# A change to a kernel

A Trainium2 kernel in raw Bass. Each change is traced through the code before it is run; then its result is given, and at the end why.

## The inputs

From the reference program:

~~~python
kernel_name = 'mk_xattn_ffn_d2_seqx_r4_0bff32'
~~~

The reference program's inputs, by name, type and shape:

~~~text
x: float32 [8, 512, 256]
ctx_2048: float32 [8, 1024, 512]
mask_BxS2_ik0: int32 [8, 1024]
L0_xattn_Wq: float32 [256, 1024]
L0_xattn_Wkv: float32 [512, 2048]
L0_xattn_null_kv: float32 [2, 64]
L0_xattn_Wout: float32 [1024, 256]
L0_xattn_ln_scale: float32 [256]
L0_xattn_ln_bias: float32 [256]
L0_ffn_w_gate: float32 [1024, 256]
L0_ffn_w_up: float32 [1024, 256]
L0_ffn_w_down: float32 [256, 1024]
L1_xattn_b: float32 [1]
L1_ffn_w1: float32 [256, 1024]
L1_ffn_b1: float32 [1024]
L1_ffn_w2: float32 [1024, 256]
L1_ffn_b2: float32 [256]
~~~

## The kernel

This version passes the check below. Parts that the changes do not touch are left out, as marked.

~~~python
from contextlib import ExitStack
import numpy as np
import concourse.bass as bass
from concourse import mybir
from concourse.alu_op_type import AluOpType as ALU
F32 = mybir.dt.float32
F32R = mybir.dt.float32r
BF16 = mybir.dt.bfloat16
I32 = mybir.dt.int32
ACT = mybir.ActivationFunctionType
AX_X = mybir.AxisListType.X
P = 128
D = 256
DC = D // P
S = 512
QT = S // P
M = 1024
MT = M // P
C = 512
CC = C // P
SLOT = 1024
HALF = S // 2
def identity(nc, pool, ident, sem):
    nc.gpsimd.memset(ident[:, :], 0.0).then_inc(sem, 1)
    pool.wait_ge(sem, 1)
    nc.gpsimd.affine_select(out=ident[:, :], in_=ident[:, :], compare_op=ALU.not_equal, fill=1.0,
                            base=0, pattern=[[-1, P]], channel_multiplier=1).then_inc(sem, 1)
def alone(eng):
    eng.nop(nofuse=True)
def cross_attention_16(nc, batches, x, ctx, Wq, Wkv, null_kv, Wout, ln_scale, ln_bias, x1):
    HEADS, DH = 16, 64
    INNER = HEADS * DH
    PAIRS = HEADS // 2
# ... lines 34 to 44 stand in the diff
    assert PER_QUAD % 2 == 0 and PER_BATCH % 2 == 0
    class At:
        def __init__(self, b, q, odd, last_quad, final):
            self.b, self.q, self.odd, self.final = b, q, odd, final
            self.last_quad, self.last = last_quad, last_quad and odd == 1
            self.more = not (self.last and final)
            self.par = odd
            self.names = ((LAST if self.more else FINAL) if self.last else ODD) if odd else EVEN
        def even(self):
            return At(self.b, self.q, 0, self.last_quad, self.final)
        def next_quad(self):
            return (0 if self.last_quad else self.q + 1), self.b * QUADS + (self.q + 1)
        def slot(self, name):
# ... lines 58 to 67 stand in the diff
            return self.b * (PAIRS * STEPS) + self.q * (2 * STEPS) + (self.odd * STEPS + s)
        def half(self, h):
            return self.b * (PAIRS * 2) + self.q * 4 + (2 * self.odd + h)
        def bank0(self, s):
            return self.b * BANK0 + self.q * (2 * STEPS + 4) + (self.odd * (STEPS + 2) + s + 1)
        def bank0_norm(self, h):
            return self.b * BANK0 + self.q * (2 * STEPS + 4) + (self.odd * (STEPS + 2) + STEPS + 1 + h)
    def odd_offset(odd):
        return len(EVEN) if odd else 0
    def head_slot(name):
        n = HEAD.index(name)
        return n % 2, n // 2
    def all_pairs(eng, body):
        def quad(b, q, last_quad, final):
            body(At(b, q, 0, last_quad, final))
            body(At(b, q, 1, last_quad, final))
        def batch(b, first, final):
            if first:
                quad(b, 0, False, final)
            with eng.Fori(1 if first else 0, QUADS - 1) as q:
                quad(b, q, False, final)
            quad(b, QUADS - 1, True, final)
        batch(0, True, False)
        if batches > 2:
            with eng.Fori(1, batches - 1) as b:
                batch(b, False, False)
        batch(batches - 1, False, True)
    with ExitStack() as es:
# ... lines 96 to 111 left out
        ctx_in = [sb(f"ctx_in{i}", [P, 2, C]) for i in range(2)]
        cT = [sb(f"cT{i}", [P, CC, M], F32R) for i in "hl"]
        x_in, xn = sb("x_in", [P, QT, D]), sb("xn", [P, QT, D])
        xT = [sb(f"xT{i}", [P, DC, S], F32R) for i in "hl"]
        stats, mv, rstd = ([sb(f"{n}{i}", [P, QT, w]) for i in "xy"] for n, w in (("stats", 6), ("mv", 2), ("rstd", 1)))
        k_raw, q_raw = sb("k_raw", [P, M]), sb("q_raw", [P, 2, S])
        kst = [[sb(f"kst{i}{e}", [P, M], F32R) for e in range(2)] for i in range(2)]
        qs = [[sb(f"qs{i}{w}", [P, 2, S], F32R) for w in "hl"] for i in range(2)]
# ... lines 120 to 131 left out
        oT = sb("oT", [P, PAIRS, S])
# ... lines 133 to 135 left out
        slot = [es.enter_context(nc.psum_tensor(f"a_slot{i}", [P, SLOT], F32)) for i in range(2)]
# ... lines 137 to 143 left out
        slot_full, slot_free = [sem(f"slot_full{i}") for i in range(2)], [sem(f"slot_free{i}") for i in range(2)]
        tb_full, tb_free = [sem(f"tb_full{i}") for i in range(2)], [sem(f"tb_free{i}") for i in range(2)]
# ... lines 146 to 162 left out
        def _(sp):
# ... lines 164 to 171 left out
            def load_context(b, g):
                if not (isinstance(b, int) and b == 0 and g < 2):
# ... lines 174 to 186 left out
            def residual(b):
                if not (isinstance(b, int) and b == 0):
# ... lines 189 to 200 left out
            def body(at):
                if not (at.last_quad and at.final):
                    nq, quad = at.next_quad()
                    if at.last_quad and not at.odd:
# ... lines 205 to 208 left out
                    load_kq(at.pair(2), nq * (2 * P) + at.odd * P)
                    if not at.odd:
# ... lines 211 to 221 left out
        def _(pool):
# ... lines 223 to 243 left out
            def split_kq(pair, par, k_slot, q_slot):
                pool.wait_ge(slot_free[k_slot[0]], k_slot[1] + 1)
                alone(pool)
                for e in range(2):
                    nc.gpsimd.tensor_scalar(kst[par][e][:, :], k_raw[:, :], 1.0, 0.0, ALU.mult, ALU.add
                                            ).then_inc(k_hi, 1)
                pool.wait_ge(slot_free[q_slot[0]], q_slot[1] + 1)
                alone(pool)
                split(q_raw[:, :, :], [t[:, :, :] for t in qs[par]], q_split, pair * 2)
# ... lines 253 to 270 left out
            split_kq(0, 0, head_slot("K1'"), head_slot("Q'"))
            split_weights_kq(1)
            def body(at):
                if at.last and at.more:
                    root(0, at.b + 1)
                if at.more:
                    split_kq(at.pair(1), 1 - at.par, at.slot("K1'"), at.slot("Q'"))
                if not (at.last_quad and at.final):
                    split_weights_kq(at.pair(2))
                    if not at.odd:
                        i, n = at.slot("V1")
# ... lines 282 to 288 left out
        def _(pe):
            def acquire(where):
                i, n = where
                pe.wait_ge(slot_free[i], n)
# ... lines 293 to 319 left out
            def queries(where, pair):
                pe.wait_ge(wq_split, pair * 2 + 2)
                out = acquire(where)
                for e in range(2):
                    for c in range(DC):
                        both = [w[:, c * 2 + e, :, :].rearrange("p r d -> p (r d)") for w in wq]
                        mm = three(out[:, e * S:(e + 1) * S], both, [t[:, c, :] for t in xT], c == 0, c == DC - 1)
                mm.then_inc(slot_full[where[0]], 1)
            def values(where, quad, i):
                if i == 0:
                    pe.wait_ge(wv_split, quad * 2 + 2)
                out = acquire(where)
                for t in range(4):
                    m = (4 * i + t) * P
                    for c in range(CC):
                        mm = three(out[:, t * 256:(t + 1) * 256], [a[:, c, m:m + P] for a in cT],
                                   [w[:, c, :] for w in wv], c == 0, c == CC - 1)
                mm.then_inc(slot_full[where[0]], 1)
            def null_scores(where, b):
                pe.wait_ge(slot_free[where[0]], where[1] + 1)
# ... lines 340 to 342 left out
                        mm = three(tb[0][:, t * HEADS:(t + 1) * HEADS], [a[:, c, t * P:(t + 1) * P] for a in xT],
                                   [w[:, c, :] for w in wn], c == 0, c == DC - 1)
                mm.then_inc(tb_full[0], 1)
            def scores(where, pair, par, s):
                t, e = s // 2, s % 2
                if s == 0:
                    pe.wait_ge(k_lo, pair * 2 + 2)
                    pe.wait_ge(q_split, pair * 2 + 2)
                out = acquire(where)
                for n in range(2):
                    for w in range(2):
                        mm = nc.tensor.matmul(out[:, n * 512:(n + 1) * 512], qs[par][w][:, e, t * P:(t + 1) * P],
                                              kst[par][e][:, n * 512:(n + 1) * 512], start=(w == 0), stop=(w == 1))
                mm.then_inc(slot_full[where[0]], 1)
            def transposes(at, s):
                i, n = at.score_slot(s)
                pe.wait_ge(slot_free[i], n + 1)
                for k in range(2):
                    pe.wait_ge(tb_free[k], at.bank0(s) if k == 0 else at.step(s))
                    for j in range(4):
                        m = (4 * k + j) * P
                        mm = nc.tensor.transpose(tb[k][:, j * P:(j + 1) * P], p[s % 2][:, m:m + P], ident[:, :])
                    mm.then_inc(tb_full[k], 1)
            def weighted_values(at, h, quarter):
# ... lines 367 to 378 stand in the diff
                        mm = nc.tensor.matmul(pv[h][e * DH:(e + 1) * DH, 0:HALF], v[:, k, col:col + DH], pt[h][:, e, k, :],
                                              start=(k == 0), stop=(k == MT - 1))
                if quarter == 3:
                    mm.then_inc(pv_done, 1)
            def spread_norms(at, h):
                pe.wait_ge(r_done, at.half(h) * 3 + 3)
                pe.wait_ge(tb_free[0], at.bank0_norm(h))
                out = tb[0][:, :].rearrange("p (w q) -> p w q", w=2)
                for w in range(2):
                    for t in range(2):
                        src = rmat[:, h, w, 2 * t:2 * t + 2, :].rearrange("p e d -> p (e d)")
                        mm = nc.tensor.transpose(out[:, w, t * P:(t + 1) * P], src, ident[:, :])
                mm.then_inc(tb_full[0], 1)
            def output(at):
                where = at.slot("OUT")
                out = acquire(where)
                pe.wait_ge(norm_done, at.half(2))
                for t in range(QT):
                    for j in range(PAIRS):
                        mm = nc.tensor.matmul(out[:, t * D:(t + 1) * D], oT[:, j, t * P:(t + 1) * P], wout[:, j, :],
                                              start=(j == 0), stop=(j == PAIRS - 1))
                mm.then_inc(slot_full[where[0]], 1)
            pe.wait_ge(ident_done, 2)
            for g in range(4):
                context_slot(head_slot(f"C{g}"), 0, g)
            x_slot(head_slot("X"), 0)
            for n in range(2):
                keys(head_slot(f"K{n}'"), 0, n)
            queries(head_slot("Q'"), 0)
# ... lines 408 to 419 stand in the diff
                        if s == 4:
# ... lines 421 to 450 stand in the diff
            def filled(where):
                i, n = where
                act.wait_ge(slot_full[i], n + 1)
                return slot[i]
            def copy_k(where, pair, n):
                src = filled(where)
                if n == 0:
                    act.wait_ge(k_lo, pair * 2)
                    act.wait_ge(k_hi, pair * 2)
                nc.scalar.copy(k_raw[:, n * 512:(n + 1) * 512], src[:, 0:512]).then_inc(slot_free[where[0]], 1)
            def copy_q(where, pair):
                src = filled(where)
                act.wait_ge(q_split, pair * 2)
                nc.scalar.copy(q_raw[:, :, :], src[:, :].rearrange("p (e m) -> p e m", e=2)
                               ).then_inc(slot_free[where[0]], 1)
            def exponent(where, step, s):
                act.wait_ge(bias_done, step + 1)
                src = filled(where)
                nc.scalar.activation(p[s % 2][:, :], src[:, :], ACT.Exp, bias=bias[:, s:s + 1], scale=SCALE,
                                     accum_out=dsum[:, s:s + 1]).then_inc(slot_free[where[0]], 1)
            def store_turned(at, s):
                act.wait_ge(tb_full[0], at.bank0(s) + 1)
                h, t, e = s // 4, (s // 2) % 2, s % 2
                nc.scalar.copy(pt[h][:, e, 0:4, t * P:(t + 1) * P],
                               tb[0][:, :].rearrange("p (k q) -> p k q", k=4)).then_inc(tb_free[0], 1)
            def null_exponent(at, h):
                act.wait_ge(z_done, at.half(h) + 1)
                nc.scalar.activation(p0[:, 4 * h:4 * h + 4], zb[:, 4 * h:4 * h + 4], ACT.Exp).then_inc(p0_done, 1)
            def copy_norm(at, h):
                act.wait_ge(tb_full[0], at.bank0_norm(h) + 1)
                act.wait_ge(norm_done, at.half(h))
                nc.scalar.copy(rb[:, :, :], tb[0][:, :].rearrange("p (w q) -> p w q", w=2)).then_inc(tb_free[0], 1)
            def copy_hi(where, dst, c):
                src = filled(where)[:, :].rearrange("p (c m) -> p c m", c=c)
                nc.scalar.copy(dst, src).then_inc(hi_done, 1)
            for g in range(4):
                copy_hi(head_slot(f"C{g}"), cT[0][:, :, g * 256:(g + 1) * 256], CC)
            copy_hi(head_slot("X"), xT[0][:, :, :], DC)
            for n in range(2):
                copy_k(head_slot(f"K{n}'"), 0, n)
            copy_q(head_slot("Q'"), 0)
            exponent(head_slot("S0'"), 0, 0)
# ... lines 493 to 500 stand in the diff
                        if s == 4:
# ... lines 502 to 531 stand in the diff
                    if at.more:
                        exponent(at.slot("S0'"), at.step(8), 0)
            all_pairs(act, body)
        @block.vector
        def _(dve):
            def filled(where):
                i, n = where
                dve.wait_ge(slot_full[i], n + 1)
                return slot[i]
            def maximum(where, step, s, par):
                src = filled(where)
                nc.vector.tensor_reduce(negmax[:, s:s + 1], src[:, :], AX_X, ALU.max, negate=True
                                        ).then_inc(max_done, 1)
                dve.wait_ge(max_done, step + 1)
                nc.vector.tensor_scalar(bias[:, s:s + 1], negmax[:, s:s + 1], SCALE, neg_null[par][:, s:s + 1],
                                        ALU.mult, ALU.min).then_inc(bias_done, 1)
            def store_turned(at, s):
                dve.wait_ge(tb_full[1], at.step(s) + 1)
                h, t, e = s // 4, (s // 2) % 2, s % 2
                nc.vector.tensor_copy(pt[h][:, e, 4:8, t * P:(t + 1) * P],
                                      tb[1][:, :].rearrange("p (k q) -> p k q", k=4)).then_inc(tb_free[1], 1)
            def key_lo(pair, par, e):
                dve.wait_ge(k_hi, pair * 2 + e + 1)
                own, other = slice(e * DH, (e + 1) * DH), slice((1 - e) * DH, (2 - e) * DH)
                nc.vector.tensor_tensor(kst[par][e][other, :], k_raw[own, :], kst[par][e][own, :].bitcast(F32),
                                        ALU.subtract).then_inc(k_lo, 1)
            def null_scores(b):
                fills = b * BANK0
                dve.wait_ge(tb_full[0], fills + 1)
# ... lines 561 to 563 left out
            def null_of_pair(pair_in_batch, pair, par):
                nc.vector.tensor_copy(neg_null[par][:, :].rearrange("p (t e) -> p t e", e=2),
                                      null_all[:, :, bass.ds(pair_in_batch * 2, 2)]).then_inc(null_ready, 1)
                dve.wait_ge(null_ready, pair + 1)
            def null_shift(at, h):
                c = slice(4 * h, 4 * h + 4)
                dve.wait_ge(bias_done, at.step(4 * h + 3) + 1)
                nc.vector.tensor_tensor(zb[:, c], bias[:, c], neg_null[at.par][:, c], ALU.subtract).then_inc(z_done, 1)
            def denominators(at, h):
# ... lines 573 to 575 left out
                i, k = at.score_slot(4 * h + 3)
                dve.wait_ge(slot_free[i], k + 1)
# ... lines 578 to 587 left out
            def normalise(at, h):
                n = at.half(h)
                dve.wait_ge(pv_done, n + 1)
                dve.wait_ge(tb_free[0], at.bank0_norm(h) + 1)
                nc.vector.tensor_tensor(tmp[:, :], pv[h][:, 0:HALF], rb[:, 0, :], ALU.mult).then_inc(tmp_done, 1)
                dve.wait_ge(tmp_done, n + 1)
                dst = oT[:, :, h * HALF:(h + 1) * HALF]
                dst = dst[:, at.q * 2 + at.odd, :] if isinstance(at.q, int) else \
                    dst[:, bass.ds(at.q * 2 + at.odd, 1), :].rearrange("p o n -> p (o n)")
                nc.vector.scalar_tensor_tensor(out=dst, in0=rb[:, 1, :], scalar=null_v[:, 0:1], in1=tmp[:, :],
                                               op0=ALU.mult, op1=ALU.add).then_inc(norm_done, 1)
# ... lines 599 to 611 left out
            def normalise_x(b):
                dve.wait_ge(rstd_done[0], b * 2 + 2)
                if not (isinstance(b, int) and b <= 1):
# ... lines 615 to 619 left out
            def write_lo(where, b, g):
                parts = [t[:, :, g * 256:(g + 1) * 256] for t in cT] if g < 4 else [t[:, :, :] for t in xT]
                src = filled(where)[:, :].rearrange("p (c m) -> p c m", c=CC if g < 4 else DC)
                dve.wait_ge(hi_done, b * 5 + (g + 1))
                nc.vector.tensor_tensor(parts[1], src, parts[0].bitcast(F32), ALU.subtract
                                        ).then_inc(slot_free[where[0]], 1)
            def normalise_y(at):
                i, n = at.slot("OUT")
                dve.wait_ge(slot_free[i], n + 1)
                statistics(1, [yn[:, t, :] for t in range(QT)], 1e-6, at.b)
                dve.wait_ge(rstd_done[1], at.b * 2 + 2)
                for t in range(QT):
                    ins = nc.vector.tensor_scalar(yn[:, t, :], yn[:, t, :], mv[1][:, t, 0:1], rstd[1][:, t, :],
                                                  ALU.subtract, ALU.mult)
                ins.then_inc(yn_done, 1)
            dve.wait_ge(const_loaded, 7 * 16)
            nc.vector.tensor_tensor(wq_null.rearrange("p c (h d) -> p (c h) d", h=HEADS),
                                    wq_all.rearrange("p c (h d) -> p (c h) d", h=HEADS),
                                    null_k[:, :].unsqueeze(1).to_broadcast([P, DC * HEADS, DH]), ALU.mult
                                    ).then_inc(null_done, 1)
            dve.wait_ge(null_done, 1)
            nc.vector.tensor_reduce(wn_raw[:, :, :].rearrange("p c h -> p (c h)"),
                                    wq_null.rearrange("p c (h d) -> p (c h) d", h=HEADS), AX_X, ALU.add
                                    ).then_inc(null_done, 1)
            dve.wait_ge(null_done, 2)
            nc.vector.tensor_copy(wn[0][:, :, :], wn_raw[:, :, :]).then_inc(null_done, 1)
            dve.wait_ge(null_done, 3)
            nc.vector.tensor_tensor(wn[1][:, :, :], wn_raw[:, :, :], wn[0][:, :, :].bitcast(F32), ALU.subtract
                                    ).then_inc(null_done, 1)
            x_statistics(0)
            normalise_x(0)
            for g in range(5):
                write_lo(head_slot(f"C{g}" if g < 4 else "X"), 0, g)
            for e in range(2):
# ... lines 654 to 678 stand in the diff
                            null_of_pair(at.q * 2 + (at.odd + 1), nxt, 1 - at.par)
                    if s == 5:
                        denominators(at, 0)
                    if s == 6:
# ... lines 683 to 701 stand in the diff
    F = 1024
    FC = F // P
    ROUND = 1.5 * 2.0 ** 23
    TAIL = 3
    with ExitStack() as es:
        def sb(name, shape, dt=F32):
            return es.enter_context(nc.sbuf_tensor("b_" + name, shape, dt))
        def sem(name):
            return es.enter_context(nc.semaphore("b_" + name))
        ident, identb, ones = sb("ident", [P, P]), sb("identb", [P, P], BF16), sb("ones", [P, P])
        raw = [sb(f"raw{i}", [P, 2048]) for i in range(3)]
        wsum, wmean, wscale = sb("wsum", [P, 3]), sb("wmean", [P, 3]), sb("wscale", [P, 3])
        wq = [sb(f"wq{i}", [P, 2048], BF16) for i in range(3)]
        wT = [sb(f"wT{i}", [P, 2048], BF16) for i in range(3)]
        x_in = [sb(f"x_in{i}", [P, QT, D]) for i in range(2)]
        xn, xr = sb("xn", [P, QT, D]), sb("xr", [P, QT, D])
        xq, xqT = sb("xq", [P, QT, D], BF16), sb("xqT", [P, QT, D], BF16)
        stats, mv, rstd, half = sb("stats", [P, QT, 6]), sb("mv", [P, QT, 2]), sb("rstd", [P, QT, 1]), sb("half", [P, QT, 1])
        xmax, xinv, xs = sb("xmax", [P, QT]), sb("xinv", [P, QT]), sb("xs", [P, QT])
        gscale, uscale = sb("gscale", [P, QT]), sb("uscale", [P, QT])
        sg = [sb(f"sg{i}", [P, F]) for i in range(2)]
        h = [sb(f"h{i}", [P, F]) for i in range(2)]
        hs = [sb(f"hs{i}", [P, F]) for i in range(2)]
        hq = [sb(f"hq{i}", [P, F], BF16) for i in range(2)]
        hqT = [sb(f"hqT{i}", [P, F], BF16) for i in range(2)]
# ... lines 727 to 831 left out
        def _(act):
            for i, (rows, cols) in enumerate(BLOCKS):
                for part in range(2):
                    act.wait_ge(wT_full, 2 * i + part + 1)
                    nc.scalar.copy(wT[i][:, part * F:(part + 1) * F], hT[:, :]).then_inc(wT_done, 1)
            with act.Fori(0, batches // 2) as k:
                for i in range(2):
                    b = k * 2 + i
                    act.wait_ge(xT_full, b + 1)
                    nc.scalar.copy(xqT[:, :, :].rearrange("p t d -> p (t d)"), xT[:, :]).then_inc(xqT_done, 1)
                    for n in range(QT + 2):
# ... lines 843 to 851 left out
                        if n >= 2:
                            m = n - 2
                            act.wait_ge(hT_full, b * QT + (m + 1))
                            nc.scalar.copy(hqT[m % 2][:, :], hT[:, :]).then_inc(hqT_done, 1)
# ... lines 856 to 955 left out
def cross_attention_8(nc, batches, x2, ctx, mask, b_logit, x3):
    HEADS, DH = 8, 32
    GH = 4
    GROUPS = HEADS // GH
    GD = GH * DH
    STEPS = QT * GH
    US = STEPS // 2
    AHEAD = 2
    OPEN = ["K0'", "K1'", "K2'", "K3'", "Q0'", "Q1'", "S0'", "S1'"]
    EXTRA = {5: "K0'", 7: "K1'", 9: "K2'", 11: "K3'", 12: "Q0'", 13: "Q1'"}
    FILLS = []
    for s in range(STEPS):
        FILLS += [f"S{s + AHEAD}" if s + AHEAD < STEPS else f"S{s + AHEAD - STEPS}'"]
        FILLS += [EXTRA[s]] if s in EXTRA else []
    FINAL = [f"S{s}" for s in range(AHEAD, STEPS)]
    assert len(OPEN) % 2 == 0 and len(FILLS) % 2 == 0
    BIG = 3e38
    class Group:
        def __init__(self, b, g, first, last):
# ... lines 975 to 979 left out
            self.fills = FINAL if self.last else FILLS
        def slot(self, name):
            n = len(OPEN) + self.fills.index(name)
            return n % 2, self.index * (len(FILLS) // 2) + n // 2
        def score_slot(self, s):
            if s >= STEPS:
                return self.slot(f"S{s - STEPS}'")
            if s >= AHEAD:
                return self.slot(f"S{s}")
            n = len(OPEN) - AHEAD + s
            return n % 2, self.index * (len(FILLS) // 2) + n // 2
        def step(self, s):
            return self.index * STEPS + s
# ... lines 993 to 1017 left out
    def wait(eng, semaphore, value):
        if not isinstance(value, int) or value > 0:
            eng.wait_ge(semaphore, value)
    with ExitStack() as es:
# ... lines 1022 to 1035 left out
        qT = [sb(f"qT{g}", [P, GH, S], F32R) for g in range(GROUPS)]
# ... lines 1037 to 1042 left out
        slot = [es.enter_context(nc.psum_tensor(f"c_slot{i}", [P, SLOT], F32)) for i in range(2)]
# ... lines 1044 to 1047 left out
        slot_full, slot_free = [sem(f"slot_full{i}") for i in range(2)], [sem(f"slot_free{i}") for i in range(2)]
        tb_full, tb_free = [sem(f"tb_full{i}") for i in range(2)], [sem(f"tb_free{i}") for i in range(2)]
# ... lines 1050 to 1152 left out
        def _(pe):
            def acquire(where):
                wait(pe, slot_free[where[0]], where[1])
# ... lines 1156 to 1173 left out
            def scores(where, g, s, operands=()):
                for i, n in operands:
                    pe.wait_ge(slot_free[i], n + 1)
                out = acquire(where)
                t, e = s // GH, s % GH
                for n in range(2):
                    mm = nc.tensor.matmul(out[:, n * 512:(n + 1) * 512], qT[g][:, e, t * P:(t + 1) * P],
                                          kT[g][:, e, n * 512:(n + 1) * 512], start=True, stop=True)
                mm.then_inc(slot_full[where[0]], 1)
            def transposes(gr, s):
                pe.wait_ge(exp_done, gr.step(s) + 1)
                for k in range(2):
                    wait(pe, tb_free[k], gr.step(s))
                    for j in range(4):
                        m = (4 * k + j) * P
                        mm = nc.tensor.transpose(tb[k][:, j * P:(j + 1) * P], p[s % 2][:, m:m + P], ident[:, :])
                    mm.then_inc(tb_full[k], 1)
            def weighted_values(b, g, h, unit, k):
                if k == 0:
                    for i in range(2):
                        pe.wait_ge(tb_free[i], unit * US + US)
                    pe.wait_ge(v_loaded[g], b * 16 + 16)
                    wait(pe, scaled, unit - 1)
                for e in range(GH):
                    mm = nc.tensor.matmul(pv[h][e * DH:(e + 1) * DH, 0, :], v[g][:, k, e * DH:(e + 1) * DH],
                                          pt[h][:, e, k, :], start=(k == 0), stop=(k == MT - 1))
                if k == MT - 1:
                    mm.then_inc(pv_done, 1)
# ... lines 1202 to 1209 left out
            for two in range(2):
                turn_queries(open_slot(f"Q{two}'"), 0, two)
            scores(open_slot("S0'"), 0, 0, [open_slot(n) for n in OPEN[:-AHEAD]])
            scores(open_slot("S1'"), 0, 1)
            def body(gr):
                for s in range(STEPS):
                    h = s // US
                    if s + AHEAD < STEPS:
                        scores(gr.score_slot(s + AHEAD), gr.g, s + AHEAD)
                    elif not gr.last:
                        operands = [gr.slot(n) for n in EXTRA.values()] if s + AHEAD == STEPS else []
                        scores(gr.score_slot(s + AHEAD), gr.next_g, s + AHEAD - STEPS, operands)
# ... lines 1222 to 1225 left out
                    if gr.unit_before(h):
                        weighted_values(*gr.unit_before(h), s % US)
# ... lines 1228 to 1233 left out
            for k in range(MT):
                weighted_values(end.b, end.g, 1, end.unit(1), k)
            turn_back(end.b, end.g, 1, end.unit(1))
        @block.scalar
        def _(act):
            def copy_out(where, dst, n):
                act.wait_ge(slot_full[where[0]], where[1] + 1)
                nc.scalar.copy(dst, slot[where[0]][:, 0:n].bitcast(F32R)).then_inc(slot_free[where[0]], 1)
            def exponent(where, index, g, s):
                act.wait_ge(slot_free[where[0]], where[1] + 1)
                wait(act, tb_full[1], index * STEPS + (s - 1))
                if s % US == 0:
                    wait(act, rden_done, index * 2 + (s // US - 3))
                nc.scalar.activation(p[s % 2][:, :], masked[s % 2][:, :], ACT.Exp, bias=shift[:, s % 4:s % 4 + 1],
                                     scale=-1.0, accum_out=dsum[:, g, s // GH, s % GH:s % GH + 1]
                                     ).then_inc(exp_done, 1)
            def store_turned(gr, s):
                act.wait_ge(tb_full[0], gr.step(s) + 1)
                t = (s // GH) % 2
                nc.scalar.copy(pt[s // US][:, s % GH, 0:4, t * P:(t + 1) * P],
                               tb[0][:, :].rearrange("p (k q) -> p k q", k=4)).then_inc(tb_free[0], 1)
            def copy_sums(b, g, h, unit):
                act.wait_ge(pv_done, unit + 1)
                wait(act, pv_turned, unit)
                nc.scalar.copy(pvs[:, :], pv[h][:, 0, :]).then_inc(pv_copied, 1)
            def copy_operand(where, name, g):
# ... lines 1260 to 1262 left out
                else:
                    copy_out(where, qT[g][:, 2 * n:2 * n + 2, :].rearrange("p e q -> p (e q)"), 2 * S)
            for name in OPEN[:-AHEAD]:
                copy_operand(open_slot(name), name, 0)
            exponent(open_slot("S0'"), 0, 0, 0)
            def body(gr):
                for s in range(STEPS):
                    if s + 1 < STEPS:
                        exponent(gr.score_slot(s + 1), gr.index, gr.g, s + 1)
                    elif not gr.last:
                        exponent(gr.score_slot(s + 1), gr.index + 1, gr.next_g, 0)
# ... lines 1274 to 1277 left out
                    store_turned(gr, s)
# ... lines 1279 to 1283 left out
        def _(dve):
# ... lines 1285 to 1311 left out
            def minimum(where, index, s):
                dve.wait_ge(slot_full[where[0]], where[1] + 1)
                wait(dve, exp_done, index * STEPS + (s - 1))
                alone(dve)
                nc.vector.tensor_tensor_reduce(masked[s % 2][:, :], slot[where[0]][:, :], penalty[:, :], 1.0, BIG,
                                               ALU.add, ALU.min, shift[:, s % 4:s % 4 + 1]
                                               ).then_inc(slot_free[where[0]], 1)
            def store_turned(gr, s):
                dve.wait_ge(tb_full[1], gr.step(s) + 1)
                t = (s // GH) % 2
                nc.vector.tensor_copy(pt[s // US][:, s % GH, 4:8, t * P:(t + 1) * P],
                                      tb[1][:, :].rearrange("p (k q) -> p k q", k=4)).then_inc(tb_free[1], 1)
# ... lines 1324 to 1344 left out
            minimum(open_slot("S0'"), 0, 0)
            minimum(open_slot("S1'"), 0, 1)
            def body(gr):
                for s in range(STEPS):
                    if s + AHEAD < STEPS:
                        minimum(gr.score_slot(s + AHEAD), gr.index, s + AHEAD)
                    elif not gr.last:
                        if s + AHEAD == STEPS and gr.next_g == 0:
                            i, n = gr.score_slot(STEPS - 1)
                            dve.wait_ge(slot_free[i], n + 1)
                            make_penalty(gr.next_b)
                        minimum(gr.score_slot(s + AHEAD), gr.index + 1, s + AHEAD - STEPS)
                    store_turned(gr, s)
# ... lines 1358 to 1368 left out
def gelu_ffn(nc, batches, x3, w1, b1, w2, b2, out):
# ... lines 1370 to 1377 left out
    with ExitStack() as es:
# ... lines 1379 to 1390 left out
        xT = [sb(f"xT{i}", [P, DC, S], F32R) for i in "hl"]
        h = [sb(f"h{i}", [P, S]) for i in range(2)]
        hs = [sb(f"hs{i}", [P, FC, S], F32R) for i in "hl"]
        x_psum = es.enter_context(nc.psum_tensor("d_px", [P, DC * S], F32))
        h_psum = [es.enter_context(nc.psum_tensor(f"d_ph{i}", [P, S], F32)) for i in range(2)]
        y_psum = [es.enter_context(nc.psum_tensor(f"d_py{i}", [P, S], F32)) for i in range(2)]
# ... lines 1397 to 1497 left out
        def _(act):
            def x_high(b):
                act.wait_ge(x_turned, b + 1)
                nc.scalar.copy(xT[0][:, :, :], x_psum[:, :].rearrange("p (c m) -> p c m", c=DC)).then_inc(x_hi, 1)
# ... lines 1502 to 1514 left out
        def _(dve):
# ... lines 1516 to 1525 left out
            def normalise(b, i):
                dve.wait_ge(rstd_done, b + 1)
                for t in range(QT):
                    ins = nc.vector.tensor_scalar(xn[:, t, :], x_in[i][:, t, :], mv[:, t, 0:1], rstd[:, t, :],
                                                  ALU.subtract, ALU.mult)
                ins.then_inc(xn_done, 1)
# ... lines 1532 to 1536 left out
            normalise(0, 0)
# ... lines 1538 to 1542 left out
            def body(k, i, last, final):
                b = k * 2 + i
                for m in range(FC):
# ... lines 1546 to 1548 left out
                    if not last:
                        if m == 0:
                            statistics(b + 1, 1 - i, k + (i + 1))
                        if m == 3:
                            normalise(b + 1, 1 - i)
# ... lines 1554 to 1563 left out
def two_layers(nc, batches, x, ctx, mask, Wq, Wkv, null_kv, Wout, ln_scale, ln_bias, w_gate, w_up, w_down,
               b_logit, w1, b1, w2, b2, out):
    x1, x2, x3 = (nc.dram_tensor(n, (batches, S, D), F32, kind="Internal").ap() for n in ("x1", "x2", "x3"))
# ... lines 1567 to 1586 left out
~~~

## The check

Each version is built for the chip and then run in the instruction-level simulator with its race detector on. The run must end, and the outputs must be finite and agree with the reference within bounds. A version can fail by a data race, a semaphore race, a deadlock, NaN or inf, wrong values, a read of memory that it has not written, or a refusal by the build. The simulator fills memory that was never written with NaN and refuses most reads of bytes that still belong to an earlier tile.

## Change 1, to the kernel above

~~~diff
--- before.py
+++ after.py
@@ -34,11 +34,11 @@
     QUADS = PAIRS // 2
     STEPS = 8
     SCALE = DH ** -0.5
-    EVEN = ["S1", "K0'", "S2", "K1'", "S3", "Q'", "S4", "V0", "V1", "S5", "S6", "S7", "S0'"]
-    ODD = ["S1", "K0'", "S2", "K1'", "S3", "Q'", "S4", "S5", "S6", "S7", "S0'"]
-    LAST = ["S1", "C0", "S2", "C1", "S3", "C2", "S4", "C3", "S5", "X", "S6", "K0'", "S7", "K1'", "Q'", "OUT", "S0'"]
-    FINAL = [n for n in LAST if n[0] == "S" and n != "S0'"] + ["OUT"]
-    HEAD = ["C0", "C1", "C2", "C3", "X", "K0'", "K1'", "Q'", "S0'"]
+    EVEN = ["S2", "K0'", "S3", "K1'", "S4", "Q'", "S5", "V0", "S6", "V1", "S7", "S0'", "S1'"]
+    ODD = ["S2", "K0'", "S3", "K1'", "S4", "Q'", "S5", "S6", "S7", "S0'", "S1'"]
+    LAST = ["S2", "C0", "S3", "C1", "S4", "C2", "S5", "C3", "S6", "X", "S7", "K0'", "K1'", "Q'", "OUT", "S0'", "S1'"]
+    FINAL = [n for n in LAST if n[0] == "S" and n[-1] != "'"] + ["OUT"]
+    HEAD = ["C0", "C1", "C2", "C3", "X", "K0'", "K1'", "Q'", "S0'", "S1'"]
     BANK0 = PAIRS * (STEPS + 2) + 1
     PER_QUAD = len(EVEN) + len(ODD)
     PER_BATCH = (QUADS - 1) * PER_QUAD + len(EVEN) + len(LAST)
@@ -58,10 +58,12 @@
             n = len(HEAD) + odd_offset(self.odd) + self.names.index(name)
             return n % 2, self.b * (PER_BATCH // 2) + self.q * (PER_QUAD // 2) + n // 2
         def score_slot(self, s):
-            if s in (0, 8):
-                n = len(HEAD) + odd_offset(self.odd) - 1 + (len(self.names) if s == 8 else 0)
-                return n % 2, self.b * (PER_BATCH // 2) + self.q * (PER_QUAD // 2) + n // 2
-            return self.slot(f"S{s}")
+            if 2 <= s < 8:
+                return self.slot(f"S{s}")
+            if s >= 8:
+                return self.slot(f"S{s - 8}'")
+            n = len(HEAD) + odd_offset(self.odd) - 2 + s
+            return n % 2, self.b * (PER_BATCH // 2) + self.q * (PER_QUAD // 2) + n // 2
         def pair(self, plus=0):
             return self.b * PAIRS + self.q * 2 + (self.odd + plus)
         def step(self, s):
@@ -367,12 +369,10 @@
                 if quarter == 0:
                     pe.wait_ge(tb_free[0], at.bank0(4 * h + 3) + 1)
                     pe.wait_ge(tb_free[1], at.step(4 * h + 3) + 1)
-                    if h == 0:
-                        at_even = at.even()
-                        for name in ("V0", "V1"):
-                            i, n = at_even.slot(name)
-                            pe.wait_ge(slot_free[i], n + 1)
                     pe.wait_ge(norm_done, at.half(0))
+                if h == 0 and quarter in (0, 2):
+                    i, n = at.even().slot(f"V{quarter // 2}")
+                    pe.wait_ge(slot_free[i], n + 1)
                 for k in range(2 * quarter, 2 * quarter + 2):
                     for e in range(2):
                         col = at.odd * P + e * DH
@@ -408,12 +408,18 @@
             pe.wait_ge(const_loaded, 7 * 16)
             pe.wait_ge(null_done, 4)
             null_scores(head_slot("X"), 0)
-            scores(head_slot("S0'"), 0, 0, 0)
+            for s in range(2):
+                scores(head_slot(f"S{s}'"), 0, 0, s)
             def body(at):
                 nxt = at.pair(1)
                 for s in range(STEPS):
-                    if s < 7:
-                        scores(at.slot(f"S{s + 1}"), None, at.par, s + 1)
+                    if s < 6:
+                        scores(at.slot(f"S{s + 2}"), None, at.par, s + 2)
+                    elif not at.last:
+                        scores(at.slot(f"S{s - 6}'"), nxt, 1 - at.par, s - 6)
+                    transposes(at, s)
+                    if s >= 4:
+                        weighted_values(at, 0, s - 4)
                     if at.last and at.more:
                         if s < 4:
                             context_slot(at.slot(f"C{s}"), at.b + 1, s)
@@ -421,30 +427,26 @@
                             x_slot(at.slot("X"), at.b + 1)
                         if s in (5, 6):
                             keys(at.slot(f"K{s - 5}'"), nxt, s - 5)
+                        if s == 7:
+                            queries(at.slot("Q'"), nxt)
                     elif at.more:
                         if s < 2:
                             keys(at.slot(f"K{s}'"), nxt, s)
                         if s == 2:
                             queries(at.slot("Q'"), nxt)
-                    if s >= 4:
-                        weighted_values(at, 0, s - 4)
-                    transposes(at, s)
-                    if s == 7 and not at.last:
-                        scores(at.slot("S0'"), nxt, 1 - at.par, 0)
-                    if s == 3 and not at.odd:
-                        for i in range(2):
-                            values(at.slot(f"V{i}"), at.b * QUADS + at.q, i)
+                    if s in (3, 4) and not at.odd:
+                        values(at.slot(f"V{s - 3}"), at.b * QUADS + at.q, s - 3)
                 spread_norms(at, 0)
                 for quarter in range(4):
                     weighted_values(at, 1, quarter)
                 spread_norms(at, 1)
                 if at.last:
                     if at.more:
-                        queries(at.slot("Q'"), nxt)
                         null_scores(at.slot("X"), at.b + 1)
                     output(at)
                     if at.more:
-                        scores(at.slot("S0'"), nxt, 1 - at.par, 0)
+                        for s in range(2):
+                            scores(at.slot(f"S{s}'"), nxt, 1 - at.par, s)
             all_pairs(pe, body)
         @block.scalar
         def _(act):
@@ -493,8 +495,9 @@
             def body(at):
                 nxt = at.pair(1)
                 for s in range(STEPS):
-                    if s < 7:
-                        exponent(at.slot(f"S{s + 1}"), at.step(s + 1), s + 1)
+                    if s < 7 or not at.last:
+                        exponent(at.score_slot(s + 1), at.step(s + 1), (s + 1) % STEPS)
+                    store_turned(at, s)
                     if at.last and at.more:
                         if s < 4:
                             copy_hi(at.slot(f"C{s}"), cT[0][:, :, s * 256:(s + 1) * 256], CC)
@@ -502,30 +505,25 @@
                             copy_hi(at.slot("X"), xT[0][:, :, :], DC)
                         if s in (5, 6):
                             copy_k(at.slot(f"K{s - 5}'"), nxt, s - 5)
+                        if s == 7:
+                            copy_q(at.slot("Q'"), nxt)
                     elif at.more:
                         if s < 2:
                             copy_k(at.slot(f"K{s}'"), nxt, s)
                         if s == 2:
                             copy_q(at.slot("Q'"), nxt)
-                    store_turned(at, s)
-                    if s == 7:
-                        copy_norm(at, 0)
-                        if not at.last:
-                            exponent(at.slot("S0'"), at.step(8), 0)
-                    if s == 3 and not at.odd:
-                        for i in range(2):
-                            where = at.slot(f"V{i}")
-                            nc.scalar.copy(v[:, 4 * i:4 * i + 4, :],
-                                           filled(where)[:, :].rearrange("p (t n) -> p t n", t=4)
-                                           ).then_inc(slot_free[where[0]], 1)
+                    if s in (3, 4) and not at.odd:
+                        where = at.slot(f"V{s - 3}")
+                        nc.scalar.copy(v[:, 4 * (s - 3):4 * (s - 2), :],
+                                       filled(where)[:, :].rearrange("p (t n) -> p t n", t=4)
+                                       ).then_inc(slot_free[where[0]], 1)
                     if s == 4:
                         null_exponent(at, 0)
                     if s == 6:
                         null_exponent(at, 1)
-                copy_norm(at, 1)
+                for h in range(2):
+                    copy_norm(at, h)
                 if at.last:
-                    if at.more:
-                        copy_q(at.slot("Q'"), nxt)
                     where = at.slot("OUT")
                     nc.scalar.copy(yn[:, :, :], filled(where)[:, :].rearrange("p (t d) -> p t d", t=QT)
                                    ).then_inc(slot_free[where[0]], 1)
@@ -654,25 +652,25 @@
                 key_lo(0, 0, e)
             null_scores(0)
             null_of_pair(0, 0, 0)
-            maximum(head_slot("S0'"), 0, 0, 0)
+            for s in range(2):
+                maximum(head_slot(f"S{s}'"), s, s, 0)
             def body(at):
                 nxt = at.pair(1)
                 for s in range(STEPS):
-                    if s < 7:
-                        maximum(at.slot(f"S{s + 1}"), at.step(s + 1), s + 1, at.par)
-                    if at.last and at.more:
-                        if s < 4:
-                            write_lo(at.slot(f"C{s}"), at.b + 1, s)
-                        if s == 4:
-                            write_lo(at.slot("X"), at.b + 1, 4)
+                    if s < 6:
+                        maximum(at.slot(f"S{s + 2}"), at.step(s + 2), s + 2, at.par)
+                    elif not at.last:
+                        maximum(at.slot(f"S{s - 6}'"), at.step(s + 2), s - 6, 1 - at.par)
                     store_turned(at, s)
                     if at.last and at.more:
+                        if s < 5:
+                            write_lo(at.slot(f"C{s}" if s < 4 else "X"), at.b + 1, s)
                         if s == 0:
                             x_statistics(at.b + 1)
                         if s == 2:
                             normalise_x(at.b + 1)
-                    if s in (4, 5) and not at.last:
-                        key_lo(nxt, 1 - at.par, s - 4)
+                    if s in (3, 4) and not at.last:
+                        key_lo(nxt, 1 - at.par, s - 3)
                     if s == 3:
                         null_shift(at, 0)
                         if not at.last:
@@ -683,19 +681,18 @@
                         repeat_norms(at, 0)
                         null_shift(at, 1)
                     if s == 7:
-                        if not at.last:
-                            maximum(at.slot("S0'"), at.step(8), 0, 1 - at.par)
                         denominators(at, 1)
                         repeat_norms(at, 1)
-                        normalise(at, 0)
-                normalise(at, 1)
+                for h in range(2):
+                    normalise(at, h)
                 if at.last:
                     if at.more:
                         for e in range(2):
                             key_lo(nxt, 1 - at.par, e)
                         null_scores(at.b + 1)
                         null_of_pair(0, nxt, 1 - at.par)
-                        maximum(at.slot("S0'"), at.step(8), 0, 1 - at.par)
+                        for s in range(2):
+                            maximum(at.slot(f"S{s}'"), at.step(8 + s), s, 1 - at.par)
                     normalise_y(at)
             all_pairs(dve, body)
 def ternary_ffn(nc, batches, x1, w_gate, w_up, w_down, x2):
~~~

### Trace

1. The diff, hunk by hunk.
   - Name lists: two score fills (S0', S1') are opened ahead, and `V0`/`V1` and the `LAST` order move. Touches `slot[0..1]`, `slot_full`, `slot_free`.
   - `score_slot`: new index for s = 0, 1 and for s >= 8.
   - `weighted_values`: the V waits are split over quarters 0 and 2.
   - PE head and body: `scores(s+2)` now comes before `transposes(s)`; keys, values and queries come after.
   - ACT body: `exponent(s+1)`, then `store_turned(s)`, then the copies. `copy_norm(0)` moves to the end and `copy_q` moves to s == 7.
   - DVE: `maximum` runs two steps ahead, `key_lo` is at s = 3, 4, and both `normalise` calls come at the end.

2. Fill numbering. HEAD has 10 names, EVEN 13, ODD 11, LAST 17. PER_QUAD = 24 and PER_BATCH = 3·24 + 13 + 17 = 102, both even. The PE order in an even pair is S2,K0' / S3,K1' / S4,Q' / S5,V0 / S6,V1 / S7 / S0' / S1', which equals EVEN. ODD is the same without V0 and V1. In LAST: S2,C0 … S5,C3, S6,X, S7,K0', then K1' at s = 6, Q' at s = 7, OUT, S0', S1'. The order matches the list. For s = 0, `score_slot` gives n = 8 (HEAD's S0') in the first pair and n = 10+13-2 = 21 in the odd pair; EVEN's S0' is index 11, and 10+11 = 21. The numbering holds.

3. Does a slot wait close a cycle? First pair, step 0: S2 is n = 10, slot 0, and needs slot_free[0] >= 5 (C0, C2, X, K1', S0'), the last from `exponent(0)` in ACT's head. K0' is n = 11, slot 1, and needs S1' released by `exponent(1)`, which is ACT's first instruction of step 0 and whose `maximum` is in DVE's head. Middle: S7, S0', S1' are n = 20, 21, 22; S1' needs S7 freed by `exponent(7)` at ACT step 6, ahead of any ACT wait on S1'. At s = 6 DVE waits for S0', which needs `key_lo` of the next pair (DVE steps 3 and 4) and the Pool splits after K1' and Q'. In LAST, Q' and OUT are filled before S0' on PE, and copied and released before S0' on ACT. No cycle shows.

4. `weighted_values(0, quarter)` for s = 4..7. Quarter 0 reads v[:, 0:2] after V0's release; quarter 2 reads v[:, 4:6] after V1's. PE issues V1 in step 4 and quarter 2 runs in step 6. Each quarter 1 or 3 inherits the wait of the quarter before it. In the odd pair both waits name the even pair's fills, already passed. Covered.

5. kst, qs and neg_null. `split_kq` for the next pair waits on the releases of K1' and Q', both issued on PE after the previous pair's S7. `scores` with s == 0 waits on k_lo and q_split >= pair·2+2, and s = 1 follows on the same queue. `null_of_pair` for the next pair runs at s == 3, before `maximum` at s = 6 reads `neg_null[1 - at.par]`. These are ordered.

6. bias and dsum columns. DVE's `maximum` for S0' at s = 6 rewrites bias[:, 0]. It waits for slot_full of S0', issued on PE after `transposes(0)`, which waits for `exponent(0)`'s release. `null_shift(at, 0)` read column 0 at s == 3, earlier on DVE, and `maximum` waits on its own `max_done` before it rewrites the column. Nothing open here.

7. The two p buffers. Writer: `exponent` writes `p[s % 2][:, :]`, all 1024 columns. Reader: `transposes` reads `p[s % 2][:, m:m + P]`, with k = 0 taking columns 0..511 and k = 1 taking 512..1023, and each k has its own `mm.then_inc(tb_full[k], 1)`. Question: what keeps `exponent(s+1)` from overwriting p[(s+1)%2] while the k = 1 half of `transposes(s-1)` still reads it?
   `exponent(s+1)` waits only on bias_done and slot_full of S(s+1). In the old PE body, S(s+1) was issued in step s, after `transposes(s-1)` in step s-1. The Trainium skill's tensor-engine page states that matmuls start and complete in program order, so the old slot_full implied that both halves had been read. In the new body `scores(at.slot(f"S{s + 2}"), …)` stands above `transposes(at, s)`, so S(s+1) is issued in step s-1 ahead of `transposes(s-1)`. Its slot_full no longer says anything about them.

8. Candidate replacements on ACT. `store_turned(at, s-1)` runs first, but it waits on `tb_full[0]` at `bank0(s-1) + 1`, which covers k = 0 only. The k = 1 transposes come later and have their own wait on tb_free[1]. bias_done of step s+1 comes from `maximum` at DVE step s-1, placed before DVE's `store_turned(s-1)`, the one that waits on tb_full[1]; so bias_done does not carry it either.

9. By hand, first even pair. Step 1: `exponent(2)` writes p[0] while `transposes(0)` may read it. Between them ACT did `copy_k(K0')` in step 0, whose slot_full follows `transposes(0)` on PE, so this trip is ordered. Steps 2 and 3 are closed by K1' and Q', steps 4 and 5 by V0 and V1. Step 6: `exponent(7)` writes p[1]; `transposes(5)` reads p[1]. In ACT's step 5 only `exponent(6)` and `store_turned(5)` are issued, with no copy behind `transposes(5)`. `null_exponent(at, 0)` at s == 4 depends on DVE's step 3, and `null_exponent(at, 1)` comes after `exponent(7)`. S7 was issued on PE in step 5 before `transposes(5)`, and its `maximum` on DVE in step 5 before `store_turned(5)`. No chain leads from the k = 1 reads of p[1] to the overwrite.

10. Other trips. The odd pair has no V fills: `exponent(5)` in step 4 meets `transposes(3)` on p[1] in the same way, and steps 5 and 6 follow. The last step shows it as well: `exponent(8)` in step 7 writes p[0] after only the first half of `transposes(6)`. The eight-head kernel names this order with `wait(act, tb_full[1], index * STEPS + (s - 1))`; here no such line stands in `exponent`.

11. pv, rb and tb[0] at the end. `copy_norm(1)` waits on norm_done of half 0; `normalise(0)` waits on pv_done and tb_free[0] before it. Of norm_done, PE's `weighted_values(1, …)` needs only the earlier count. These close.

12. Weighing. The slot order and counts are sound and no deadlock appears. The p overwrite is unordered on every pair, first at `exponent(7)` against `transposes(5)` in the very first pair. Values may well come out right when the timing is kind, but the order is missing on every schedule, so the race detector should report an SBUF write against a read. The forecast is a data race.

Verdict before the run: it fails with a data race (chance of passing: 4 in 100).

### Result

The version failed with a data race.

~~~text
RaceCondition: Single-core race (core 0)
WRITE(a_probs1) without proper synchronization with prior op READ(a_probs1) which is PE instruction #313, but this WRITE is only synchronized with PE instructions through #312.
Prior Instruction I-1327 :  PE Matmult wait:S[a_tb_free1]>=5 out=[dt.float32@a_tb1_set:[[512, 128], [1, 128]]] in=[dt.float32@a_ident_set:[[128, 128], [1, 128]], dt.float32@a_probs1_set+512:[[1024, 128], [1, 128]]] start_tensor_calc=True stop_tensor_calc=True is_transpose=True tile_size=(128, 128) tile_position=(0, 0) 
Current Instruction I-5832 : ACT Activation wait:S[a_slot_full0]>=11 out=[dt.float32@a_probs1_set:[[1024, 128], [1, 1024]], dt.float32@a_dsum_set+7:[[8, 128], [1, 1]]] in=[dt.float32@a_slot0_set:[[1024, 128], [1, 1024]], dt.float32@a_bias_set+7:[[8, 128], [1, 1]], 0.125, 0] func=ActivationFunctionType.Exp  update:S[a_slot_free0]++1
~~~

## Trying a fix

Step 9's pair exactly: the WRITE is `exponent(7)` (`a_dsum_set+7`, waiting `a_slot_full0` >= 11), the READ is the k = 1 half of `transposes(5)` (`a_probs1_set+512`, waiting `a_tb_free1` >= 5). The repair must hold every `exponent` for `tb_full[1]` two steps back, covering step 10 too.

~~~diff
--- before.py
+++ after.py
@@ -467,4 +467,6 @@
                                ).then_inc(slot_free[where[0]], 1)
             def exponent(where, step, s):
+                if not isinstance(step, int) or step > 1:
+                    act.wait_ge(tb_full[1], step - 1)
                 act.wait_ge(bias_done, step + 1)
                 src = filled(where)
~~~

Only `transposes` raises `tb_full[1]`, once per step, so count `step - 1` means step - 2 has read both halves of its buffer. Steps 0 and 1 have no earlier reader, and the guard keeps a negative count out. The awaited transposes need only earlier releases from ACT and DVE, so no cycle appears, also across pairs and batches. The remaining risk is a second race in left-out code, hidden until now by the early stop; a pass is likely. Chance of passing: 88 in 100.

The patched version passed the check.

The pass bears out the missing order, and the wait cures it; the patched version was not run on a chip. It gives up `exponent` overlapping the second-half transposes two steps back. "must hold every `exponent`" overstates: K, Q and V copies already order many. "need only earlier releases from ACT and DVE" is false: before `transposes(6)`, PE can wait in `scores` on `q_split`, raised by Pool. That only `transposes` raises `tb_full[1]` holds for the printed lines; some PE lines are left out.

## Why change 1 failed

The rule comes from the code: `exponent` may rewrite `p[s % 2]` only after both halves of the transposes two steps back have read it. Before the change, PE's queue order put those transposes ahead of the fill, so `slot_full` covered both halves.

A chip is open to harm too: the Trainium skill's architecture page says engines run in parallel and meet only through semaphores. Late reads could take the later step's probabilities.

The trace in hindsight. The forecast was right. Steps 7 to 9 decided it, and step 9 named the exact pair.

Step 10 is false in "The last step shows it as well: `exponent(8)` in step 7 writes p[0] after only the first half". At s == 6 ACT runs `null_exponent(at, 1)`, whose `z_done` comes from `null_shift(at, 1)`, behind DVE's `store_turned(at, 6)` and its `tb_full[1]` wait, so both halves of `transposes(6)` are done.

Step 12 is false in "unordered on every pair". In a `LAST` pair C0 to C3, X and K0' are filled after `transposes(0)` to `transposes(5)`, and ACT copies each before the next `exponent`, so `exponent(7)` is ordered there. The same copies order `exponent(5)` and `exponent(6)` there, so step 10's sentence on the odd pair is false for a `LAST` pair.

The pass of the patched version, with this one wait added, agrees with the closed doubts of steps 3 to 6 and 11.

To carry over. When a producer's fill is moved ahead of a consumer on the same queue, list what the fill's semaphore used to imply about that consumer, and check each half of a buffer read under two separate semaphores, including indirect chains through other engines.
